# A change to a kernel

A Trainium2 kernel in Tile for eight cores. Each change is traced through the code before it is run; then its result is given, and at the end why.

## The inputs

From the reference program:

~~~python
kernel_name = 'mk_seq_preln_d2_jaxref_r4_504046'
~~~

The reference program's inputs, by name, type and shape, before any split over the cores:

~~~text
L0_attn_y_all: bfloat16 [4, 2048, 256]
L0_attn_Wq: bfloat16 [64, 256]
L0_attn_bq: bfloat16 [64]
L0_attn_Wk: bfloat16 [64, 256]
L0_attn_bk: bfloat16 [64]
L0_attn_Wv: bfloat16 [64, 256]
L0_attn_bv: bfloat16 [64]
L0_attn_Wo: bfloat16 [256, 64]
L0_attn_bo: bfloat16 [256]
L0_ffn_weight: bfloat16 [256, 256]
L0_ffn_bias: bfloat16 [256]
L1_attn_W_Q: bfloat16 [256, 256]
L1_attn_W_K: bfloat16 [256, 256]
L1_attn_W_V: bfloat16 [256, 256]
L1_attn_W_O: bfloat16 [256, 256]
L1_ffn_W_r: bfloat16 [256, 256]
L1_ffn_W_k: bfloat16 [256, 256]
L1_ffn_W_v: bfloat16 [256, 256]
L1_ffn_mu_r: bfloat16 [256]
L1_ffn_mu_k: bfloat16 [256]
~~~

## The kernel

This version passes the check below.

~~~python
import heapq
from contextlib import ExitStack
import ml_dtypes
import numpy as np
from concourse import bass, mybir
from concourse.libnrt import ArmIdentity, get_dma_mask_from_physical
BF = mybir.dt.bfloat16
F32 = mybir.dt.float32
ALU = mybir.AluOpType
AF = mybir.ActivationFunctionType
AX = mybir.AxisListType
TS = [256] * 8
NCH = len(TS)
BASE = [sum(TS[:i]) for i in range(NCH)]
KBS = [(c, o) for c in range(NCH) for o in range(TS[c] // 128)]
FAST = 6
BIG = 76.0
LSTAG = [0, 8000, 8000, 8000, 8000, 8000, 8000, 8000]
FDEF = [4, 5, 5, 6, 6, 6, 7, 7]
def run(streams):
    done, started, heap, seq = {}, {}, [], 0
    pend = dict(streams)
    while pend or heap:
        for nm in list(pend):
            fn, deps, dt = pend[nm]
            if all((d[2:] in started) if d.startswith("s:") else (d in done) for d in deps):
                t0 = max([0] + [started[d[2:]] if d.startswith("s:") else done[d] for d in deps]) + dt
                started[nm] = t0
                heapq.heappush(heap, (t0, seq, nm, fn()))
                seq += 1
                del pend[nm]
        t, _, nm, g = heapq.heappop(heap)
        try:
            dt = next(g)
            heapq.heappush(heap, (t + dt, seq, nm, g))
            seq += 1
        except StopIteration:
            done[nm] = t
def input_shard_spec():
    return {
        "L0_attn_y_all": (("core_a", "core_b"), None, None),
        "L1_attn_W_Q": ("hbm", None),
        "L1_attn_W_K": ("hbm", None),
        "L1_attn_W_V": ("hbm", None),
    }
def _tables():
    bf = ml_dtypes.bfloat16
    t = {}
    p = np.arange(128)
    t["ident"] = np.eye(128, dtype=np.float32).astype(bf)
    for L in sorted(set(TS)):
        o = L // 2
        mk = np.zeros((2, 128, L // 128, o), np.float32)
        mq = np.zeros((2, o // 128, 128, L), np.float32)
        for h in range(2):
            kpos = np.concatenate([h * o + np.arange(o), (1 - h) * o + np.arange(o)])
            qpos = h * o + np.arange(o)
            ok = kpos[:, None] <= qpos[None, :]
            mk[h] = np.where(ok, 0.0, -1e30).reshape(L // 128, 128, o).transpose(1, 0, 2)
            mq[h] = np.where(ok.T, 0.0, -1e30).reshape(o // 128, 128, L)
        t[f"mk{L}"] = mk.astype(bf)
        t[f"mq{L}"] = mq.astype(bf)
    t["negk"] = np.where(p[:, None] <= p[None, :], 0.0, -1e30).astype(bf)
    t["negtri"] = np.tile(np.where(p[None, :] <= p[:, None], 0.0, -1e30), (1, 4)).astype(bf)
    theta = (1.0 / np.float32(10000.0) ** (np.arange(0, 16, 2, dtype=np.float32) / np.float32(16))).astype(np.float32)
    ang = np.outer(np.arange(2048, dtype=np.float32), theta).astype(np.float32)
    ang = np.concatenate([ang, ang], -1)
    co = np.tile(np.cos(ang).astype(np.float32).T, (8, 1)).reshape(128, NCH, 1, TS[0])
    si = np.tile(np.sin(ang).astype(np.float32).T, (8, 1)).reshape(128, NCH, 1, TS[0])
    t["cs"] = np.concatenate([co, si], 2).reshape(128, NCH, 2 * TS[0]).astype(bf)
    sel = np.zeros((128, 68), np.float32)
    hm = np.zeros((128, 4), np.float32)
    for r in range(128):
        hm[r, (r % 64) // 16] = 1
        if r < 64:
            sel[r, 64 + r // 16] = 1
        else:
            sel[r, (r - 64) // 16] = 1
    t["sel1"] = sel.astype(bf)
    t["hm"] = hm
    sel0 = np.zeros((65, 65), np.float32)
    sel0[:64, 64] = 1
    t["sel0"] = sel0.astype(bf)
    oh = np.zeros((128, 8, 512), np.float32)
    for j in range(4):
        oh[64 + j, j, :] = 1
        oh[j, 4 + j, :] = 1
    t["oh"] = oh.astype(bf)
    return t
def kernel(tc, ins, outs):
    nc = tc.nc
    dve, act, pool, pe, sp = nc.vector, nc.scalar, nc.gpsimd, nc.tensor, nc.sync
    EP = mybir.EngineType.Pool
    ES = mybir.EngineType.SP
    out = outs[0]
    a0 = {k[len("L0_attn_"):]: v for k, v in ins.items() if k.startswith("L0_attn_")}
    f0 = {k[len("L0_ffn_"):]: v for k, v in ins.items() if k.startswith("L0_ffn_")}
    a1 = {k[len("L1_attn_"):]: v for k, v in ins.items() if k.startswith("L1_attn_")}
    f1 = {k[len("L1_ffn_"):]: v for k, v in ins.items() if k.startswith("L1_ffn_")}
    tabs = {k: nc.inline_tensor(np.ascontiguousarray(v), name="tab_" + k) for k, v in _tables().items()}
    inv = {}
    for k in range(128):
        a = ArmIdentity(k, n=128)
        inv[a.logical] = a.pa
    with ExitStack() as es:
        cp = es.enter_context(tc.sbuf_pool(name="const", bufs=1))
        wp = es.enter_context(tc.sbuf_pool(name="work", bufs=2))
        w1 = es.enter_context(tc.sbuf_pool(name="work1", bufs=2))
        pw = es.enter_context(tc.sbuf_pool(name="pexp", bufs=4))
        dp = es.enter_context(tc.tile_pool(name="dram", bufs=1, space=bass.MemoryType.DRAM))
        psS = es.enter_context(tc.psum_pool(name="psS", bufs=2))
        psA = es.enter_context(tc.psum_pool(name="psA", bufs=1))
        psL = es.enter_context(tc.psum_pool(name="psL", bufs=2))
        psP = es.enter_context(tc.psum_pool(name="psP", bufs=1))
        def ct(shape, dt, name):
            return cp.tile(shape, dt, name=name)
        def psum(stream):
            pl = psL if stream == "L" else psP
            def mm():
                return pl.tile([128, 512], F32, name="mm" + stream, tag="mm")
            def mmb():
                return pl.tile([128, 1024], BF, name="mmb" + stream, tag="mm")
            return mm, mmb
        def scratch(stream, nf, nb_):
            pf = es.enter_context(tc.sbuf_pool(name="f" + stream, bufs=nf))
            pb = es.enter_context(tc.sbuf_pool(name="b" + stream, bufs=nb_))
            def tf(n, name):
                return pf.tile([128, 512], F32, name=name + stream, tag="f")[:, 0:n]
            def tb(n, name):
                return pb.tile([128, 512], BF, name=name + stream, tag="b")[:, 0:n]
            return tf, tb
        mmL, mmbL = psum("L")
        mmP, mmbP = psum("P")
        tfL, tbL = scratch("L", 4, 6)
        tfP, tbP = scratch("P", 1, 10)
        tfF, tbF = scratch("F", 2, 4)
        h_sp = sp.partition_id() % 2
        y = a0["y_all"]
        xin = [ct([128, TS[c] // 128, 256], BF, f"xin{c}") for c in range(NCH)]
        def load_x(c):
            o = TS[c] // 2
            nb = o // 128
            sp.dma_start(out=xin[c][:, 0:nb, :],
                         in_=y[0, bass.ds(h_sp * o + BASE[c], o), :].rearrange("(i p) d -> p i d", p=128))
            sp.dma_start(out=xin[c][:, nb:2 * nb, :],
                         in_=y[0, bass.ds(h_sp * (-o) + (BASE[c] + o), o), :].rearrange("(i p) d -> p i d", p=128))
        def ldw(name, shape, src, e, dt=BF):
            t_ = ct(shape, dt, "raw_" + name)
            e.dma_start(out=t_[:], in_=src)
            return t_
        def wfull(w):
            return w[:, :].rearrange("(i p) d -> p i d", p=128)
        load_x(0)
        warm = ct([1, 2], F32, "warm")
        dve.memset(warm[:], 0.0)
        act.activation(warm[:], warm[:], AF.Exp)
        wkq = ct([128, 256], BF, "raw_kq")
        act.dma_start(out=wkq[0:64, :], in_=a0["Wk"][:, :])
        act.dma_start(out=wkq[64:128, :], in_=a0["Wq"][:, :])
        ident = ldw("ident", [128, 128], tabs["ident"][:, :], act)
        wv0 = ldw("v0", [64, 256], a0["Wv"][:, :], act)
        wo0 = ldw("o0", [128, 2, 64], a0["Wo"][:, :].rearrange("(i p) d -> p i d", p=128), act)
        bk0b = ldw("bk0", [64, 1], a0["bk"].rearrange("(p o) -> p o", o=1), pool)
        bq0b = ldw("bq0", [64, 1], a0["bq"].rearrange("(p o) -> p o", o=1), pool)
        bv0b = ldw("bv0", [64, 1], a0["bv"].rearrange("(p o) -> p o", o=1), pool)
        bo0b = ct([65, 256], BF, "bo0b")
        pool.dma_start(out=bo0b[64:65, :], in_=a0["bo"].rearrange("(o d) -> o d", o=1))
        f0w = ldw("f0w", [128, 2, 256], wfull(f0["weight"]), pool)
        biasW = ct([128, 256], BF, "biasW")
        dve.memset(biasW[:], 0.0)
        pool.dma_start(out=biasW[0:1, :], in_=f0["bias"].rearrange("(o d) -> o d", o=1))
        MQ = ct([128, 256], BF, "MQ")
        MK = {}
        for L in sorted(set(TS)):
            MK[L] = ct([128, L // 128, L // 2], BF, f"MK{L}")
        def load_mk(L):
            sp.dma_start(out=MK[L][:], in_=tabs[f"mk{L}"][bass.ds(h_sp, 1), :, :, :].rearrange("o p j q -> p (o j) q"))
        sp.dma_start(out=MQ[:], in_=tabs["mq256"][bass.ds(h_sp, 1), 0, :, :].rearrange("o p k -> p (o k)"))
        load_mk(256)
        load_x(1)
        sel0 = ldw("sel0", [65, 65], tabs["sel0"][:, :], sp)
        w1k = ldw("w1k", [128, 256], a1["W_K"][:, :], sp)
        w1q = ldw("w1q", [128, 256], a1["W_Q"][:, :], sp)
        w1v = ldw("w1v", [128, 256], a1["W_V"][:, :], sp)
        hm = ldw("hm", [128, 4], tabs["hm"][:, :], sp, F32)
        CS = ct([128, NCH, 2 * TS[0]], BF, "CS")
        sp.dma_start(out=CS[:, 0:2, :], in_=tabs["cs"][:, 0:2, :])
        KZ = [ct([128, 8, TS[c]], BF, f"KZ{c}") for c in range(NCH)]
        sp.dma_start(out=KZ[0][:], in_=tabs["oh"][:, :, 0:TS[0]])
        negtri = ldw("negtri", [128, 512], tabs["negtri"][:, :], sp)
        negk = ldw("negk", [128, 128], tabs["negk"][:, :], sp)
        sel1 = ldw("sel1", [128, 68], tabs["sel1"][:, :], sp)
        sp.dma_start(out=KZ[1][:], in_=tabs["oh"][:, :, 0:TS[1]])
        load_x(2)
        sp.dma_start(out=CS[:, 2:NCH, :], in_=tabs["cs"][:, 2:NCH, :])
        w1o = ldw("w1o", [128, 2, 256], wfull(a1["W_O"]), sp)
        wr = ldw("wr", [128, 2, 256], wfull(f1["W_r"]), sp)
        wk = ldw("wk", [128, 2, 256], wfull(f1["W_k"]), sp)
        wv = ldw("wv", [128, 2, 256], wfull(f1["W_v"]), sp)
        mub = ct([128, 2, 2], BF, "mub")
        sp.dma_start(out=mub[:, 0, :], in_=f1["mu_r"].rearrange("(k p) -> p k", p=128), allow_slow_non_contiguous=True)
        sp.dma_start(out=mub[:, 1, :], in_=f1["mu_k"].rearrange("(k p) -> p k", p=128), allow_slow_non_contiguous=True)
        for c in range(2, NCH):
            sp.dma_start(out=KZ[c][:], in_=tabs["oh"][:, :, 0:TS[c]])
        for c in range(3, NCH):
            load_x(c)
        KT0 = [ct([65, TS[c]], BF, f"KT0_{c}") for c in range(NCH)]
        QT0 = [ct([65, TS[c] // 2], BF, f"QT0_{c}") for c in range(NCH)]
        V0 = [ct([128, TS[c] // 128, 65], BF, f"V0_{c}") for c in range(NCH)]
        VA = [ct([128, TS[c] // 128, 8, 17], BF, f"VA{c}") for c in range(NCH)]
        QG0 = [ct([68, TS[c]], BF, f"QG0_{c}") for c in range(NCH)]
        QG1 = [ct([128, TS[c]], BF, f"QG1_{c}") for c in range(NCH)]
        XT = [ct([128, 2, 2, TS[c] // 2], BF, f"XT{c}") for c in range(NCH)]
        XH = [ct([128, 256], F32, f"XH{c}") for c in range(NCH)]
        X2 = [ct([128, TS[c] // 256, 256], F32, f"X2_{c}") for c in range(NCH)]
        CT = [ct([128, TS[c] + 1], BF, f"CT{c}") for c in range(NCH)]
        RC = [ct([128, 2, max(TS[c] // 2 + 1, 129)], BF, f"RC{c}") for c in range(NCH)]
        SBG = [c >= NCH - 2 for c in range(NCH)]
        GB = [ct([128, 8, TS[c]], BF, f"GB{c}") if SBG[c] else dp.tile([8, 128, TS[c]], BF, name=f"GB{c}") for c in range(NCH)]
        SUM1 = ct([128, NCH, 2, 16], F32, "SUM1")
        dve.memset(SUM1[:], 1.0)
        SUM0 = ct([128, NCH, 2], F32, "SUM0")
        dve.memset(SUM0[:], 1.0)
        km0 = [ct([65, 1], F32, f"km0_{c}") for c in range(NCH)]
        km1 = [ct([68, 1], F32, f"km1_{c}") for c in range(NCH)]
        ones128 = ct([128, 128], BF, "ones128")
        nhalf = ct([128, 4], F32, "nhalf")
        dve.memset(ones128[:], 1.0)
        dve.memset(nhalf[:], -0.5)
        Wo0 = ct([65, 257], BF, "Wo0")
        bvp = ct([64, 65], BF, "bvp")
        mn0 = ct([128, 65], BF, "mn0")
        mxn = ct([128, 68], BF, "mxn")
        dve.memset(Wo0[0:64, 256:257], 0.0)
        dve.memset(Wo0[64:65, 256:257], 1.0)
        dve.memset(bvp[:], 0.0)
        dve.memset(mn0[:], 0.0)
        dve.memset(mxn[:], 0.0)
        def init_chunk(e, c):
            e.memset(KT0[c][64:65, :], 1.0)
            e.memset(V0[c][:, :, 64:65], 1.0)
            e.memset(VA[c][:, :, :, 16:17], 1.0)
            e.memset(QG1[c][0:64, :], 0.0)
        init_chunk(dve, 0)
        for c in range(NCH):
            dve.memset(XH[c][:], 0.0)
        dve.memset(CT[0][:, 0:1], 0.0)
        bk0 = ct([64, 1], F32, "bk0")
        bq0 = ct([64, 1], F32, "bq0")
        bq8 = ct([64, 1], F32, "bq8")
        def tr(outap, inap):
            n = inap.shape[0]
            pe.transpose(outap, inap, ident[0:n, 0:n])
        K20 = float(2 ** 20 + 1)
        MAG = float(1.5 * 2 ** 14)
        Wkq = ct([128, 2, 128], BF, "Wkq")
        Wv0 = ct([128, 2, 64], BF, "Wv0")
        Wf0 = ct([128, 2, 256], BF, "Wf0")
        def prep_l0():
            act.copy(bk0[:], bk0b[:])
            act.copy(bq0[:], bq0b[:])
            act.activation(bq8[:], bq0b[:], AF.Copy, scale=0.125)
            ps = mmbL()
            for k in range(2):
                tr(ps[:, k * 128:(k + 1) * 128], wkq[:, k * 128:(k + 1) * 128])
            for k in range(2):
                tr(ps[:, 256 + k * 64:256 + (k + 1) * 64], wv0[:, k * 128:(k + 1) * 128])
            for k in range(2):
                tr(ps[0:64, 512 + k * 128:512 + (k + 1) * 128], wo0[:, k, :])
            act.copy(Wkq[:].rearrange("p k d -> p (k d)"), ps[:, 0:256])
            act.copy(Wv0[:].rearrange("p k d -> p (k d)"), ps[:, 256:384])
            act.copy(Wo0[0:64, 0:256], ps[0:64, 512:768])
        def prep_l0b():
            act.copy(bvp[:, 64:65], bv0b[:])
            ps = mmL()
            pe.matmul(ps[0:65, 0:256], bvp[:], Wo0[0:64, 0:256], start=True, stop=True)
            dve.tensor_tensor(Wo0[64:65, 0:256], ps[64:65, 0:256], bo0b[64:65, :], ALU.add)
            src = f0w[:].rearrange("p i d -> p (i d)")
            q0 = tfL(512, "q0")
            q1 = tfL(512, "q1")
            q2 = tfL(512, "q2")
            fo = tbL(512, "fo")
            act.activation(q0, src, AF.Copy, scale=K20)
            dve.tensor_tensor(q1, q0, src, ALU.subtract)
            dve.tensor_tensor(q2, q0, q1, ALU.subtract)
            dve.tensor_scalar(fo, q2, MAG, MAG, ALU.add, ALU.subtract)
            ps = mmbL()
            for k in range(2):
                for i in range(2):
                    tr(ps[:, k * 256 + i * 128:k * 256 + (i + 1) * 128], fo[:, i * 256 + k * 128:i * 256 + (k + 1) * 128])
            dve.tensor_scalar(Wf0[:].rearrange("p k d -> p (k d)"), ps[:, 0:512], 448.0, -448.0, ALU.min, ALU.max)
        W1 = {}
        def prep_qkv():
            for nm, raw, sc in (("k", w1k, 1.0), ("q", w1q, 0.25), ("v", w1v, 1.0)):
                ps = mmbP()
                for k in range(2):
                    tr(ps[:, k * 128:(k + 1) * 128], raw[:, k * 128:(k + 1) * 128])
                W = ct([128, 2, 128], BF, "W1" + nm)
                act.activation(W[:].rearrange("p k d -> p (k d)"), ps[:, 0:256], AF.Copy, scale=sc)
                W1[nm] = W
                if nm != "v":
                    R = ct([128, 2, 128], BF, "W1r" + nm)
                    s4 = ps[:, 0:256].rearrange("p (kh t d) -> p kh t d", t=2, d=8)
                    d4 = R[:].rearrange("p k (h t d) -> p (k h) t d", t=2, d=8)
                    act.activation(d4[:, :, 0, :], s4[:, :, 1, :], AF.Copy, scale=-sc)
                    act.activation(d4[:, :, 1, :], s4[:, :, 0, :], AF.Copy, scale=sc)
                    W1[nm + "r"] = R
        def tr_full(raw):
            ps = mmbP()
            for k in range(2):
                for i in range(2):
                    tr(ps[:, k * 256 + i * 128:k * 256 + (i + 1) * 128], raw[:, i, k * 128:(k + 1) * 128])
            return ps
        WF = {}
        mu = ct([128, 2, 2], F32, "mu")
        omu = ct([128, 2, 2], F32, "omu")
        def prep_f():
            pool.tensor_copy(mu[:], mub[:])
            pool.tensor_scalar(omu[:], mu[:], -1.0, 1.0, ALU.mult, ALU.add)
            ps = tr_full(w1o)
            WOT = ct([128, 2, 256], BF, "WOT")
            act.copy(WOT[:].rearrange("p k d -> p (k d)"), ps[:, 0:512])
            WF["o"] = WOT
            for nm, raw, mi in (("r", wr, 0), ("k", wk, 1)):
                ps = tr_full(raw)
                A = ct([128, 2, 256], BF, "WA" + nm)
                B = ct([128, 2, 256], BF, "WB" + nm)
                for k in range(2):
                    act.activation(A[:, k, :], ps[:, k * 256:(k + 1) * 256], AF.Copy, scale=mu[:, mi, k:k + 1])
                    act.activation(B[:, k, :], ps[:, k * 256:(k + 1) * 256], AF.Copy, scale=omu[:, mi, k:k + 1])
                WF[nm + "A"], WF[nm + "B"] = A, B
            ps = tr_full(wv)
            Wv_ = ct([128, 2, 256], BF, "WvT")
            act.activation(Wv_[:].rearrange("p k d -> p (k d)"), ps[:, 0:512], AF.Copy, scale=0.5)
            WF["v"] = Wv_
        def LN(src, n, tag, engs, odt=BF):
            st = wp.tile([128, n, 6], F32, name=f"st_{tag}{n}")
            mv = wp.tile([128, n, 2], F32, name=f"mv_{tag}{n}")
            rs = wp.tile([128, n], F32, name=f"rs_{tag}{n}")
            o = tfL(512, "ln_" + tag) if odt == F32 else w1.tile([128, n * 256], BF, name=f"ln_{tag}{n}")
            o = o[:, 0:n * 256].rearrange("p (i d) -> p i d", d=256)
            for i in range(n):
                dve.bn_stats(st[:, i, :], src[:, i, :])
                dve.bn_aggr(mv[:, i, :], st[:, i, :])
            pool.tensor_scalar(rs[:], mv[:, :, 1], 1e-5, None, ALU.add)
            pool.tensor_tensor(rs[:], rs[:], nhalf[:, 0:n], ALU.pow)
            if "g" in engs or "a" in engs:
                nb = wp.tile([128, n], F32, name=f"nb_{tag}{n}")
                dve.scalar_tensor_tensor(nb[:], mv[:, :, 0], -1.0, rs[:], ALU.mult, ALU.mult)
            for i in range(n):
                if engs[i] == "v":
                    dve.tensor_scalar(o[:, i, :], src[:, i, :], mv[:, i, 0:1], rs[:, i:i + 1], ALU.subtract, ALU.mult)
                elif engs[i] == "g":
                    pool.tensor_scalar(o[:, i, :], src[:, i, :], rs[:, i:i + 1], nb[:, i:i + 1], ALU.mult, ALU.add)
                else:
                    act.activation(o[:, i, :], src[:, i, :], AF.Identity, bias=nb[:, i:i + 1], scale=rs[:, i:i + 1])
            return o
        def transp(src, n, ps):
            for i in range(n):
                for k in range(2):
                    tr(ps[:, (k * n + i) * 128:(k * n + i + 1) * 128], src[:, i, k * 128:(k + 1) * 128])
        def emit_main(coll):
            semi = [0]
            def newsem():
                semi[0] += 1
                return coll.sems[semi[0] - 1]
            def rank_of(arm):
                return arm.logical % 8
            def target(arm, r):
                return inv[arm.logical - arm.logical % 8 + r]
            def send(arm, dst_rank, dst_ap, src_ap, sem):
                pa = target(arm, dst_rank)
                mask = get_dma_mask_from_physical(arm.pa.phys, pa.phys)
                coll.remote_dma(dst_ap, src_ap, remote_sem=sem, pid=pa.pnc, routing_id=pa.rid, dma_engine_mask=mask)
                return bin(mask).count("1")
            lastF = []
            xhs = [newsem() for _ in range(NCH)]
            def L0(c):
                T = TS[c]
                O = T // 2
                nb = T // 128
                no = O // 128
                fast = c < FAST
                x = xin[c]
                xn = LN(x, nb, "a", "va" if fast else "vv")
                yield 2500 if nb == 2 else 4000
                ps = mmbL()
                transp(xn, nb, ps)
                xT = w1.tile([128, 2, T], BF, name=f"xT0_{T}")
                dve.tensor_copy(xT[:].rearrange("p k t -> p (k t)"), ps[:, 0:2 * T])
                yield 1000
                pa = mmL()
                for k in range(2):
                    pe.matmul(pa[0:64, 0:T], Wkq[:, k, 0:64], xT[:, k, :], start=k == 0, stop=k == 1, skip_group_check=True)
                for k in range(2):
                    pe.matmul(pa[0:64, T:T + O], Wkq[:, k, 64:128], xT[:, k, 0:O], start=False, stop=k == 1, skip_group_check=True)
                for i in range(nb):
                    for k in range(2):
                        pe.matmul(pa[:, T + O + i * 64:T + O + (i + 1) * 64], xT[:, k, i * 128:(i + 1) * 128], Wv0[:, k, :],
                                  start=False, stop=(k == 1), skip_group_check=True)
                vsrc = pa[:, T + O:T + O + nb * 64].rearrange("p (i d) -> p i d", d=64)
                if fast:
                    act.activation(KT0[c][0:64, :], pa[0:64, 0:T], AF.Identity, bias=bk0[:])
                    act.activation(QT0[c][0:64, :], pa[0:64, T:T + O], AF.Identity, bias=bq8[:], scale=0.125)
                    act.copy(V0[c][:, :, 0:64], vsrc)
                else:
                    dve.tensor_scalar(KT0[c][0:64, :], pa[0:64, 0:T], bk0[:], None, ALU.add)
                    dve.tensor_scalar(QT0[c][0:64, :], pa[0:64, T:T + O], bq0[:], 0.125, ALU.add, ALU.mult)
                    dve.tensor_copy(V0[c][:, :, 0:64], vsrc)
                yield 1500
                sq = w1.tile([64, 384], BF, name="sq0")
                pool.tensor_tensor(sq[:, 0:T], KT0[c][0:64, :], KT0[c][0:64, :], ALU.mult)
                if c > 0:
                    pool.tensor_tensor(sq[:, T:T + O], QT0[c][0:64, :], QT0[c][0:64, :], ALU.mult)
                pn = mmL()
                pe.matmul(pn[0:65, 0:T], sel0[0:64, :], sq[:, 0:T], start=True, stop=True, skip_group_check=True)
                kl = wp.tile([65, 1], F32, name="kl0")
                if c == 0:
                    dve.reduce_max(km0[c][64:65, :], pn[64:65, 0:T], AX.X)
                    exact0(c, 0)
                else:
                    pe.matmul(pn[0:65, T:T + O], sel0[0:64, :], sq[:, T:T + O], start=False, stop=True, skip_group_check=True)
                    dve.reduce_max(kl[64:65, :], pn[64:65, 0:T], AX.X)
                    dve.tensor_tensor(km0[c][64:65, :], kl[64:65, :], km0[c - 1][64:65, :], ALU.max)
                    kb_ = wp.tile([65, 1], F32, name="kb0")
                    dve.tensor_scalar(kb_[64:65, :], km0[c][64:65, :], -1.0 / 16, BIG, ALU.mult, ALU.add)
                    dve.tensor_scalar(QT0[c][64:65, :], pn[64:65, T:T + O], -4.0, kb_[64:65, :], ALU.mult, ALU.add)
                yield 2000
                kbs = [kb for kb in KBS if kb[0] <= c]
                per = 512 // O
                av = mmL()
                for g0 in range(0, len(kbs), per):
                    grp = kbs[g0:g0 + per]
                    S = mmL()
                    for s, (cc, j) in enumerate(grp):
                        st = s == 0
                        if cc == c:
                            pe.matmul(S[:, s * O:(s + 1) * O], ident[:], MK[T][:, j, :], start=st, stop=False, skip_group_check=True)
                            st = False
                        pe.matmul(S[:, s * O:(s + 1) * O], KT0[cc][:, j * 128:(j + 1) * 128], QT0[c][:], start=st, stop=True,
                                  skip_group_check=True)
                    P = tbL(512, "P0")
                    act.activation(P[:, 0:len(grp) * O], S[:, 0:len(grp) * O], AF.Exp)
                    for s, (cc, j) in enumerate(grp):
                        pe.matmul(av[0:65, 0:O], V0[cc][:, j, :], P[:, s * O:(s + 1) * O],
                                  start=(g0 + s == 0), stop=(g0 + s == len(kbs) - 1))
                    yield 900 if g0 + per < len(kbs) else 1700
                cx = wp.tile([65, 256], BF, name="cx0")
                if fast:
                    act.copy(cx[:, 0:O], av[0:65, 0:O])
                else:
                    dve.tensor_copy(cx[:, 0:O], av[0:65, 0:O])
                x1 = w1.tile([128, no, 256], F32, name=f"x1_{no}")
                for i in range(no):
                    po = mmL()
                    pe.matmul(po[:, 0:257], cx[:, i * 128:(i + 1) * 128], Wo0[:], start=True, stop=True)
                    rc_ = wp.tile([128, 1], F32, name="rc0")
                    dve.reciprocal(rc_[:], po[:, 256:257])
                    dve.tensor_copy(SUM0[:, c, i:i + 1], po[:, 256:257])
                    dve.scalar_tensor_tensor(x1[:, i, :], po[:, 0:256], rc_[:], x[:, i, :], ALU.mult, ALU.add)
                yield 2000
                xf = LN(x1, no, "b", ("a" if fast else "v") * no, F32).rearrange("p i d -> p (i d)")
                W = no * 256
                yield 2500
                qd, xq = tfL(W, "qd"), tbL(W, "xq")
                dve.scalar_tensor_tensor(qd, xf, K20, xf, ALU.mult, ALU.subtract)
                dve.scalar_tensor_tensor(qd, xf, K20, qd, ALU.mult, ALU.subtract)
                dve.tensor_scalar(xq, qd, MAG, MAG, ALU.add, ALU.subtract)
                yield 1300 if no == 1 else 2000
                ps = mmbL()
                transp(xq.rearrange("p (i d) -> p i d", d=256), no, ps)
                xqT = tbL(2 * O, "xqT")
                dve.tensor_scalar(xqT, ps[:, 0:2 * O], 448.0, -448.0, ALU.min, ALU.max)
                yield 900
                pf = mmL()
                for i in range(no):
                    for k in range(2):
                        pe.matmul(pf[:, i * 256:(i + 1) * 256], xqT[:, k * O + i * 128:k * O + (i + 1) * 128], Wf0[:, k, :],
                                  start=(k == 0 and i == 0), stop=False, skip_group_check=True)
                    pe.matmul(pf[:, i * 256:(i + 1) * 256], ones128[:], biasW[:], start=False, stop=True, skip_group_check=True)
                dve.tensor_tensor(X2[c][:].rearrange("p i d -> p (i d)"), x1[:].rearrange("p i d -> p (i d)"), pf[:, 0:W], ALU.add)
                yield 1000
                xn2 = LN(X2[c], no, "c", ("a" if fast else "v") * no)
                yield 2300
                ps = mmbL()
                transp(xn2, no, ps)
                xs = tbL(2 * O, "xs")
                if fast:
                    act.copy(xs, ps[:, 0:2 * O])
                else:
                    dve.tensor_copy(xs, ps[:, 0:2 * O])
                yield 900
                xs3 = xs.rearrange("p (k t) -> p k t", k=2)
                sem = newsem()
                for arm in tc.SwitchCoreId([EP], n=128):
                    r = rank_of(arm)
                    h = r % 2
                    n = 0
                    for d in (r, r ^ 1):
                        n += send(arm, d, XT[c][:, h, :, :], xs3, sem)
                    coll.wait_inc(sem, n, acquire=[XT[c][:]], expected_ns=1500)
                    cc = c if h == 0 else c + 1
                    if cc < NCH:
                        send(arm, r ^ 1, XH[cc][0:1, :], X2[c][127:128, no - 1, :], xhs[cc])
                    if h == 1 or c > 0:
                        coll.wait_inc(xhs[c], 16, acquire=[XH[c][0:1, :]], expected_ns=1500)
                yield 2200
            def exact0(c, t):
                pe_ = mmL()
                pe.matmul(pe_[:, 0:256], ident[:], MQ[:], start=True, stop=False)
                pe.matmul(pe_[:, 0:256], QT0[c][0:64, 0:128], KT0[c][0:64, :], start=False, stop=True)
                m0_ = wp.tile([128, 1], F32, name="m0_")
                dve.tensor_reduce(mn0[:, 64:65], pe_[:, 0:256], AX.X, ALU.max, negate=True)
                pm_ = mmL()
                pe.matmul(pm_[0:65, 0:128], mn0[:], ident[:], start=True, stop=True)
                dve.tensor_copy(QT0[c][64:65, 0:128], pm_[64:65, 0:128])
            def P1(c):
                T = TS[c]
                xt = XT[c]
                psl = slice(BASE[c], BASE[c] + T)
                nb = T // 128
                fast = c < FAST
                def rope(a, b):
                    ps = mmP()
                    n = 0
                    for w, o in ((a, 0), (b, T)):
                        for k in range(2):
                            pe.matmul(ps[:, o:o + T], W1[w][:, k, :], xt[:, :, k, :], start=n == 0, stop=k == 1, skip_group_check=True)
                            n += 1
                    t = tbP(512, "t")
                    dve.tensor_tensor(t, ps[:], CS[:, c, :], ALU.mult)
                    return t[:, 0:T], t[:, T:2 * T]
                t1, t2 = rope("k", "kr")
                kr = tbP(T, "krot")
                dve.tensor_tensor(kr, t1, t2, ALU.add)
                yield 1500
                for j in range(4):
                    if c == 0:
                        dve.tensor_scalar(KZ[c][0:64, j, :], kr[0:64, :], hm[0:64, j:j + 1], None, ALU.mult)
                        if j < 3:
                            act.activation(KZ[c][64:128, 4 + j, :], kr[64:128, :], AF.Copy, scale=hm[64:128, j:j + 1])
                        else:
                            pool.tensor_scalar(KZ[c][64:128, 4 + j, :], kr[64:128, :], hm[64:128, j:j + 1], 1.0, ALU.mult, ALU.mult)
                    else:
                        sp.dma_start(out=KZ[c][16 * j:16 * j + 16, j, :], in_=kr[16 * j:16 * j + 16, :])
                        sp.dma_start(out=KZ[c][64 + 16 * j:64 + 16 * j + 16, 4 + j, :], in_=kr[64 + 16 * j:64 + 16 * j + 16, :])
                t1, t2 = rope("q", "qr")
                dve.tensor_tensor(QG0[c][0:64, :], t1[0:64, :], t2[0:64, :], ALU.add)
                dve.tensor_tensor(QG1[c][64:128, :], t1[64:128, :], t2[64:128, :], ALU.add)
                yield 1500
                pv = mmP()
                for i in range(nb):
                    sl, bi = (i * 128) // (T // 2), (i * 128) % (T // 2)
                    for k in range(2):
                        pe.matmul(pv[:, i * 128:(i + 1) * 128], xt[:, sl, k, bi:bi + 128], W1["v"][:, k, :],
                                  start=(i == 0 and k == 0), stop=k == 1, skip_group_check=True)
                vsrc = pv[:, 0:T].rearrange("p (i h d) -> p i h d", h=8, d=16)
                if fast:
                    act.copy(VA[c][:, :, :, 0:16], vsrc)
                else:
                    dve.tensor_copy(VA[c][:, :, :, 0:16], vsrc)
                yield 700
                ksq, qsq = tbP(T, "ksq"), tbP(T, "qsq")
                pool.tensor_tensor(ksq, kr, kr, ALU.mult)
                pk = mmP()
                pe.matmul(pk[0:68, 0:T], sel1[:], ksq, start=True, stop=True, skip_group_check=True)
                yield 600
                if c == 0:
                    dve.reduce_max(km1[c][:], pk[0:68, 0:T], AX.X)
                    yield 1500
                    for t in range(nb):
                        exact1(c, t)
                        yield 2500
                    return
                kl = wp.tile([68, 1], F32, name="kl1")
                dve.reduce_max(kl[:], pk[0:68, 0:T], AX.X)
                dve.tensor_tensor(km1[c][:], kl[:], km1[c - 1][:], ALU.max)
                kb_ = wp.tile([68, 1], F32, name="kb1")
                dve.tensor_scalar(kb_[:], km1[c][:], -1.0 / 8, BIG, ALU.mult, ALU.add)
                pool.tensor_tensor(qsq[0:64, :], QG0[c][0:64, :], QG0[c][0:64, :], ALU.mult)
                pool.tensor_tensor(qsq[64:128, :], QG1[c][64:128, :], QG1[c][64:128, :], ALU.mult)
                pe.matmul(pk[0:68, T:2 * T], sel1[:], qsq, start=False, stop=True, skip_group_check=True)
                if fast:
                    act.activation(QG0[c][64:68, :], pk[64:68, T:2 * T], AF.Identity, bias=kb_[64:68, :], scale=-2.0)
                else:
                    dve.tensor_scalar(QG0[c][64:68, :], pk[64:68, T:2 * T], -2.0, kb_[64:68, :], ALU.mult, ALU.add)
                dve.tensor_scalar(QG1[c][0:4, :], pk[0:4, T:2 * T], -2.0, kb_[0:4, :], ALU.mult, ALU.add)
                yield 2200
            def exact1(c, t):
                last = BASE[c] // 128 + t
                mx = None
                for kb in range(last + 1):
                    kc, ki = KBS[kb]
                    ko = ki * 128
                    S = psS.tile([128, 1024], F32, name="S")
                    for g in range(2):
                        if kb == last:
                            pe.matmul(S[:, g * 512:(g + 1) * 512], ident[:], negtri[:], start=True, stop=False, skip_group_check=True)
                        rows = slice(g * 64, g * 64 + 64)
                        Q = QG0[c] if g == 0 else QG1[c]
                        for j in range(4):
                            pe.matmul(S[:, g * 512 + j * 128:g * 512 + (j + 1) * 128], Q[rows, t * 128:(t + 1) * 128],
                                      KZ[kc][rows, g * 4 + j, ko:ko + 128],
                                      start=(kb != last and j == 0), stop=True, skip_group_check=True)
                    mb = wp.tile([128, 8], F32, name="mx")
                    dve.tensor_reduce(mb[:], S[:].rearrange("p (g k) -> p g k", k=128), AX.X, ALU.max)
                    if mx is None:
                        mx = mb
                    else:
                        m2 = wp.tile([128, 8], F32, name="mx2")
                        dve.tensor_tensor(m2[:], mx[:], mb[:], ALU.max)
                        mx = m2
                dve.tensor_scalar(mxn[:, 64:68], mx[:, 0:4], -1.0, None, ALU.mult)
                dve.tensor_scalar(mxn[:, 0:4], mx[:, 4:8], -1.0, None, ALU.mult)
                pm = mmP()
                pe.matmul(pm[0:68, 0:128], mxn[:], ident[:], start=True, stop=True)
                dve.tensor_copy(QG0[c][64:68, t * 128:(t + 1) * 128], pm[64:68, 0:128])
                dve.tensor_copy(QG1[c][0:4, t * 128:(t + 1) * 128], pm[0:4, 0:128])
            def A1(c):
                T = TS[c]
                nqb = T // 128
                b0 = BASE[c] // 128
                cb = w1.tile([128, nqb, 128], BF, name=f"cb{nqb}")
                nkb = b0 + nqb
                hp = 1024 // T
                hb = 512 // T
                def unit(av, kb, h0, ob, first):
                    r = kb - b0
                    off = 128 * r if r > 0 else 0
                    w = T - off
                    kc, ki = KBS[kb]
                    g = h0 // 4
                    rows = slice(0, 68) if g == 0 else slice(0, 128)
                    Q = QG0[c] if g == 0 else QG1[c]
                    S = psS.tile([128, 1024], F32, name="S")
                    for i in range(hp):
                        st = i % hb == 0
                        if r >= 0 and c == 0:
                            pe.matmul(S[:, i * T:i * T + 128], ident[:], negk[:], start=st, stop=False, skip_group_check=True)
                            st = False
                        pe.matmul(S[:, i * T:i * T + w], KZ[kc][rows, h0 + i, ki * 128:ki * 128 + 128], Q[rows, off:], start=st, stop=True,
                                  skip_group_check=True)
                    P = pw.tile([128, 1024], BF, name="P", tag="P")
                    P3 = P[:].rearrange("p (i q) -> p i q", i=hp)
                    act.activation(P3[:, :, 0:w], S[:].rearrange("p (i q) -> p i q", i=hp)[:, :, 0:w], AF.Exp)
                    if r >= 0 and c > 0:
                        pool.affine_select(P3[:, :, 0:128], P3[:, :, 0:128], pattern=[[0, hp], [1, 128]],
                                           compare_op=ALU.is_ge, fill=0.0, base=0, channel_multiplier=-1)
                    def avs():
                        for i in range(hp):
                            for qb in range(off // 128, nqb):
                                o = ob(h0 + i, qb)
                                pe.matmul(av[:, o:o + 17], P3[:, i, qb * 128 - off:(qb + 1) * 128 - off], VA[kc][:, ki, h0 + i, :],
                                          start=(first and i == 0 and qb == 0),
                                          stop=(kb == nkb - 1), skip_group_check=True)
                    avq.append(avs)
                    if len(avq) > 2:
                        avq.pop(0)()
                avq = []
                def finish(av, s):
                    while avq:
                        avq.pop(0)()
                    a4 = av[:].rearrange("p (b d) -> p b d", d=17)
                    dve.tensor_copy(SUM1[:, c, s, :], a4[:, :, 16])
                    rc_ = wp.tile([128, 16], F32, name="rc1")
                    dve.reciprocal(rc_[:], SUM1[:, c, s, :])
                    H = 4 if T == 512 else 8
                    dst = cb[:].rearrange("p q (g h d) -> p g q h d", h=H, d=16)[:, s if T == 512 else 0]
                    dve.tensor_tensor(dst, a4[:, :, 0:16].rearrange("p (q h) d -> p q h d", h=H),
                                      rc_[:].rearrange("p (q h o) -> p q h o", h=H, o=1).broadcast_to([128, 16 // H, H, 16]), ALU.mult)
                if T == 512:
                    for g in range(2):
                        av = psA.tile([128, 272], F32, name="av")
                        for kb in range(nkb):
                            for pr in range(2):
                                unit(av, kb, g * 4 + pr * 2, lambda h, qb: (qb * 4 + h % 4) * 17, kb == 0 and pr == 0)
                                yield 930
                        finish(av, g)
                else:
                    av = psA.tile([128, 272], F32, name="av")
                    for kb in range(nkb):
                        for g in range(2):
                            unit(av, kb, g * 4, lambda h, qb: (qb * 8 + h) * 17, kb == 0 and g == 0)
                            yield 930
                    finish(av, 0)
                ps = mmbP()
                for qb in range(nqb):
                    tr(ps[:, qb * 128:(qb + 1) * 128], cb[:, qb, :])
                if c > 0:
                    pool.tensor_copy(CT[c][:, 0:1], CT[c - 1][:, TS[c - 1]:TS[c - 1] + 1])
                dve.tensor_copy(CT[c][:, 1:T + 1], ps[:, 0:T])
                sem = newsem()
                O = T // 2
                for arm in tc.SwitchCoreId([EP], n=128):
                    r = rank_of(arm)
                    h = r % 2
                    n = 0
                    for s in range(2):
                        n += send(arm, r - h + s, RC[c][:, h, 0:O + 1], CT[c][:, s * O:s * O + O + 1], sem)
                    coll.wait_inc(sem, n, acquire=[RC[c][:]], expected_ns=1500)
                yield 100
            def F(c):
                T = TS[c]
                O = T // 2
                no = O // 128
                n3 = no + 1
                W = no * 256
                x3 = w1.tile([128, n3, 256], F32, name=f"x3_{n3}")
                po = mmP()
                for i in range(no):
                    for s in range(2):
                        m_ = pe.matmul(po[:, i * 256:(i + 1) * 256], RC[c][:, s, 1 + i * 128:1 + (i + 1) * 128], WF["o"][:, s, :],
                                  start=(i == 0 and s == 0), stop=s == 1, skip_group_check=True)
                        if lastF and i == 0 and s == 0:
                            tc.add_manual_dep(m_.ins, lastF[-1].ins.name,
                                              mybir.DependencyInfo(mybir.DependencyClass.NoSync, mybir.DependencyReason.DATA), reason="order")
                for s in range(2):
                    pe.matmul(po[:, W:W + 256], RC[c][:, s, 0:128], WF["o"][:, s, :], start=False, stop=s == 1, skip_group_check=True)
                dve.tensor_tensor(x3[:, 0:no, :].rearrange("p i d -> p (i d)"), po[:, 0:W], X2[c][:].rearrange("p i d -> p (i d)"), ALU.add)
                dve.tensor_tensor(x3[:, no, :], po[:, W:W + 256], XH[c][:], ALU.add)
                yield 1200
                xn = LN(x3, n3, "d", "v" * n3)
                yield 3300
                ps = mmbP()
                transp(xn, n3, ps)
                xt = wp.tile([128, 2, O + 1], BF, name=f"xt3_{O}")
                p4 = ps[:, 0:2 * n3 * 128].rearrange("p (k t) -> p k t", k=2)
                dve.tensor_copy(xt[:, :, 1:O + 1], p4[:, :, 0:O])
                dve.tensor_copy(xt[:, :, 0:1], p4[:, :, O:O + 1])
                yield 1200
                pk = mmP()
                for fb in range(2):
                    n = 0
                    for A, o in (("kA", 1), ("kB", 0)):
                        for k in range(2):
                            pe.matmul(pk[:, fb * O:(fb + 1) * O], WF[A][:, k, fb * 128:(fb + 1) * 128], xt[:, k, o:o + O],
                                      start=(fb == 0 and n == 0), stop=n == 3, skip_group_check=True)
                            n += 1
                pr = pk[:, 2 * O:2 * O + W]
                for i in range(no):
                    n = 0
                    for A, o in (("rA", 1), ("rB", 0)):
                        for k in range(2):
                            pe.matmul(pr[:, i * 256:(i + 1) * 256], xt[:, k, o + i * 128:o + (i + 1) * 128], WF[A][:, k, :],
                                      start=False, stop=n == 3, skip_group_check=True)
                            n += 1
                rk, k2 = tbF(2 * O, "rk"), tbF(2 * O, "k2")
                dve.tensor_scalar(rk, pk[:, 0:2 * O], 0.0, None, ALU.max)
                dve.tensor_tensor(k2, rk, rk, ALU.mult)
                yield 1600
                th, ot = tfF(W, "th"), tbF(W, "ot")
                act.activation(th, pr[:, 0:W], AF.Tanh, scale=0.5)
                yield 1000
                pv = mmP()
                for i in range(no):
                    for fb in range(2):
                        m_ = pe.matmul(pv[:, i * 256:(i + 1) * 256], k2[:, fb * O + i * 128:fb * O + (i + 1) * 128], WF["v"][:, fb, :],
                                  start=(i == 0 and fb == 0), stop=fb == 1, skip_group_check=True)
                lastF.append(m_)
                dve.scalar_tensor_tensor(th, th, 1.0, pv[:, 0:W], ALU.add, ALU.mult)
                dve.tensor_tensor(ot, th, x3[:, 0:no, :].rearrange("p i d -> p (i d)"), ALU.add)
                yield 1500
                sem = newsem()
                for arm in tc.SwitchCoreId([EP, ES], n=128):
                    r = rank_of(arm)
                    send(arm, 0, GB[c][:, r, :] if SBG[c] else GB[c][r], ot, sem)
                    if r == 0:
                        n = sum(bin(get_dma_mask_from_physical(target(arm, s).phys, arm.pa.phys)).count("1") for s in range(8))
                        coll.wait_inc(sem, n, acquire=[GB[c][:]], expected_ns=2500)
                        for b in range(4):
                            dst = out[b, BASE[c]:BASE[c] + T, :].rearrange("(h i p) d -> h p i d", h=2, p=128)
                            for hh in range(2):
                                if SBG[c]:
                                    if no == 1:
                                        if hh == 0:
                                            sp.dma_start(out=dst.rearrange("h p i d -> p (h i) d"), in_=GB[c][:, 2 * b:2 * b + 2, :])
                                    else:
                                        sp.dma_start(out=dst[hh], in_=GB[c][:, 2 * b + hh, :].rearrange("p (i d) -> p i d", d=256))
                                else:
                                    sp.dma_start(out=dst[hh], in_=GB[c][2 * b + hh].rearrange("p (i d) -> p i d", d=256))
            def once(fn):
                fn()
                yield 100
            def init_rest():
                for c in range(1, NCH):
                    init_chunk(dve, c)
            run(dict(
                [("W0", (lambda: once(prep_l0), [], 0)), ("W0b", (lambda: once(prep_l0b), ["W0"], 2000)),
                 ("W1", (lambda: once(prep_qkv), ["W0b"], 4000)), ("I", (lambda: once(init_rest), ["W0b"], 1000)),
                 ("WF", (lambda: once(prep_f), ["P0"], 0))]
                + [(f"L{c}", (lambda c=c: L0(c), [f"s:L{c - 1}"] if c else ["W0"], LSTAG[c])) for c in range(NCH)]
                + [(f"P{c}", (lambda c=c: P1(c), [f"L{c}", "W1"], 0)) for c in range(NCH)]
                + [(f"A{c}", (lambda c=c: A1(c), [f"P{c}"] + ([f"A{c - 1}"] if c else []), 300)) for c in range(NCH)]
                + [(f"F{c}", (lambda c=c: F(c), [f"A{c}", "WF"] + ([f"F{c - 1}"] if c else []) + ([f"s:A{FDEF[c]}"] if FDEF[c] > c else []), 2500)) for c in range(NCH)]))
        shared = [t_[:] for t_ in XT + XH + RC + GB]
        with tc.collective(replica_groups=[list(range(8))], sems=4 * NCH, shared_outs=shared) as coll:
            emit_main(coll)
~~~

## The check

Each version is built for the chip and then run in the instruction-level simulator with its race detector on. The run must end, and the outputs must be finite and agree with the reference within bounds. A version can fail by a data race, a semaphore race, a deadlock, NaN or inf, wrong values, a read of memory that it has not written, or a refusal by the build. The simulator fills memory that was never written with NaN and refuses most reads of bytes that still belong to an earlier tile. Tile gives a tile its slot at its first write; tiles of one tag take their slots in the order in which the code first writes them, while other ready work may be reordered; a deadlock over slots is found when the kernel is built.

## Change 1, to the kernel above

~~~diff
--- before.py
+++ after.py
@@ -106,9 +106,9 @@
         cp = es.enter_context(tc.sbuf_pool(name="const", bufs=1))
         wp = es.enter_context(tc.sbuf_pool(name="work", bufs=2))
         w1 = es.enter_context(tc.sbuf_pool(name="work1", bufs=2))
-        pw = es.enter_context(tc.sbuf_pool(name="pexp", bufs=4))
+        pw = es.enter_context(tc.sbuf_pool(name="pexp", bufs=8))
         dp = es.enter_context(tc.tile_pool(name="dram", bufs=1, space=bass.MemoryType.DRAM))
-        psS = es.enter_context(tc.psum_pool(name="psS", bufs=2))
+        psS = es.enter_context(tc.psum_pool(name="psS", bufs=4))
         psA = es.enter_context(tc.psum_pool(name="psA", bufs=1))
         psL = es.enter_context(tc.psum_pool(name="psL", bufs=2))
         psP = es.enter_context(tc.psum_pool(name="psP", bufs=1))
@@ -592,18 +592,18 @@
                 for kb in range(last + 1):
                     kc, ki = KBS[kb]
                     ko = ki * 128
-                    S = psS.tile([128, 1024], F32, name="S")
+                    mb = wp.tile([128, 8], F32, name="mx")
                     for g in range(2):
+                        S = psS.tile([128, 512], F32, name="S")
                         if kb == last:
-                            pe.matmul(S[:, g * 512:(g + 1) * 512], ident[:], negtri[:], start=True, stop=False, skip_group_check=True)
+                            pe.matmul(S[:], ident[:], negtri[:], start=True, stop=False, skip_group_check=True)
                         rows = slice(g * 64, g * 64 + 64)
                         Q = QG0[c] if g == 0 else QG1[c]
                         for j in range(4):
-                            pe.matmul(S[:, g * 512 + j * 128:g * 512 + (j + 1) * 128], Q[rows, t * 128:(t + 1) * 128],
+                            pe.matmul(S[:, j * 128:(j + 1) * 128], Q[rows, t * 128:(t + 1) * 128],
                                       KZ[kc][rows, g * 4 + j, ko:ko + 128],
                                       start=(kb != last and j == 0), stop=True, skip_group_check=True)
-                    mb = wp.tile([128, 8], F32, name="mx")
-                    dve.tensor_reduce(mb[:], S[:].rearrange("p (g k) -> p g k", k=128), AX.X, ALU.max)
+                        dve.tensor_reduce(mb[:, g * 4:g * 4 + 4], S[:].rearrange("p (g k) -> p g k", k=128), AX.X, ALU.max)
                     if mx is None:
                         mx = mb
                     else:
@@ -622,7 +622,7 @@
                 b0 = BASE[c] // 128
                 cb = w1.tile([128, nqb, 128], BF, name=f"cb{nqb}")
                 nkb = b0 + nqb
-                hp = 1024 // T
+                hp = 512 // T
                 hb = 512 // T
                 def unit(av, kb, h0, ob, first):
                     r = kb - b0
@@ -632,7 +632,7 @@
                     g = h0 // 4
                     rows = slice(0, 68) if g == 0 else slice(0, 128)
                     Q = QG0[c] if g == 0 else QG1[c]
-                    S = psS.tile([128, 1024], F32, name="S")
+                    S = psS.tile([128, 512], F32, name="S")
                     for i in range(hp):
                         st = i % hb == 0
                         if r >= 0 and c == 0:
@@ -640,7 +640,7 @@
                             st = False
                         pe.matmul(S[:, i * T:i * T + w], KZ[kc][rows, h0 + i, ki * 128:ki * 128 + 128], Q[rows, off:], start=st, stop=True,
                                   skip_group_check=True)
-                    P = pw.tile([128, 1024], BF, name="P", tag="P")
+                    P = pw.tile([128, 512], BF, name="P", tag="P")
                     P3 = P[:].rearrange("p (i q) -> p i q", i=hp)
                     act.activation(P3[:, :, 0:w], S[:].rearrange("p (i q) -> p i q", i=hp)[:, :, 0:w], AF.Exp)
                     if r >= 0 and c > 0:
@@ -654,7 +654,7 @@
                                           start=(first and i == 0 and qb == 0),
                                           stop=(kb == nkb - 1), skip_group_check=True)
                     avq.append(avs)
-                    if len(avq) > 2:
+                    if len(avq) > 4:
                         avq.pop(0)()
                 avq = []
                 def finish(av, s):
@@ -679,9 +679,9 @@
                 else:
                     av = psA.tile([128, 272], F32, name="av")
                     for kb in range(nkb):
-                        for g in range(2):
-                            unit(av, kb, g * 4, lambda h, qb: (qb * 8 + h) * 17, kb == 0 and g == 0)
-                            yield 930
+                        for g in range(8 // hp):
+                            unit(av, kb, g * hp, lambda h, qb: (qb * 8 + h) * 17, kb == 0 and g == 0)
+                            yield 480
                     finish(av, 0)
                 ps = mmbP()
                 for qb in range(nqb):
~~~

### Trace

1. The diff, in order.
   - Pools: `pexp` goes from 4 to 8 buffers, `psS` from 2 to 4.
   - `exact1`: `mb` is created before the `g` loop. `S` becomes one [128, 512] tile per `g`. The reduce moves inside the loop and writes `mb[:, g * 4:g * 4 + 4]`.
   - `A1`: `hp = 512 // T`.
   - `unit`: `S` and `P` shrink to 512 columns, and the backlog test becomes `len(avq) > 4`.
   - Loop: `range(8 // hp)`, `g * hp`, and `yield 480`.
   - Touched: tags `S`, `P`, `mx`; the `av` bank; the host-side emission order. No semaphore is created or removed.

2. Space. `S` was 1024 fp32 = 4 KiB = two banks, twice. It is now 512 fp32 = 2 KiB = one bank, four times. PSUM totals psS 4, psA 1, psL 2 and psP 1, which is 8 banks both before and after. `P` was 4 × 2048 bytes = 8192 per partition and is now 8 × 1024 = 8192. `mx` keeps its shape. Space is unchanged.

3. `exact1` indices. It is called only under `if c == 0:`, with t = 0 and 1, so `last` is 0 or 1.
   - t=0, kb=0=last, g=0: `negtri` (512 columns) with `start=True` fills `S[:]`. Four matmuls then add at columns 0, 128, 256 and 384 with `start` False, since `kb != last` is false.
   - g=1: a new `S`, the same mask, and rows 64 to 127 with KZ indices 4 to 7.
   - t=1, kb=0: no mask. j=0 carries `start=True`, clearing that bank's bits; j=1..3 find them clear and overwrite. The Trainium skill says a start clears bits over the whole 2 KiB bank and a later matmul overwrites where the bit is clear. One tile is now one bank, so a single start per `g` suffices, as the old two starts did for two banks.
   All 512 columns are written before the reduce.

4. `mb`. `S[:].rearrange("p (g k) -> p g k", k=128)` is [128, 4, 128], and its maximum over X is [128, 4], matching the output slice. g=0 fills columns 0:4 and g=1 fills 4:8, the old layout. The readers `mx[:, 0:4]` and `mx[:, 4:8]` come after both. Is a half of `mb` read unwritten? `m2` and `mxn` sit after the `g` loop, so no.

5. `mx` slots, two of them. t=0 uses one. t=1 uses mb0 and mb1, with mb0 kept as `mx` until `m2`. The third `mx` tile waits for t=0's tile, whose last readers are the two `mxn` writes already emitted. At most two are live, so the slots suffice.

6. `A1` heads. T=256 for all chunks, so hp=2 and hb=2, and `range(4)` gives h0 = 0, 2, 4, 6. Inside `unit`, `g = h0 // 4` is 0, 0, 1, 1, so heads 0..3 use rows 0:68 with QG0 and heads 4..7 use rows 0:128 with QG1. `h0 + i` covers 0..7 once each. The local `g` in `unit` does not disturb the loop's `g`.

7. Score writes.
   - c=0, kb=0, r=0, w=256: i=0 writes the mask at 0:128 with start, then scores at 0:256 without start. Columns 128:256 have clear bits and are overwritten. i=1 has `1 % 2 != 0`, so no start: mask at 256:384, then scores at 256:512. That is correct.
   - c=0, kb=1, r=1, off=128, w=128: columns 0:128 and 256:384 are written. The exp reads `[:, :, 0:w]`, exactly those.
   - c=4, kb=3, r=-5: w=256, i=0 starts, and i=1 overwrites the rest.
   - c=7, kb=15, r=1: w=128, then `affine_select` on `P3[:, :, 0:128]` with pattern [[0,2],[1,128]], which matches two heads. `P` is SBUF, legal for that engine.

8. Are unwritten `P` columns read when w=128? `avs` runs qb from off//128=1 and reads `(qb*128 - off)` = 0 to 128. All of those are written.

9. `av` accumulation. `first` is `kb == 0 and g == 0`, so only h0=0 at kb=0 starts, at i=0, qb=0, column 0. The list is popped from the front, so that unit's matmuls are emitted first. All others go to columns (qb*8+h)*17 with h up to 7; the last ends at 15*17+17 = 272. 272 fp32 = 1088 bytes, inside one bank, so one start serves. At c=0, kb=0, off=0, so both qb blocks are written; kb=1 adds only qb=1, as causality asks. `finish` drains the list before reading `av`, so all 16 groups are complete.

10. `P` slots against the longer backlog. After an append the list holds up to five, then one is popped, so unit n's `avs` is emitted at the end of unit n+4. The slot of P n is wanted again by P n+8, whose exp is emitted three units later. Could the last units of chunk c hold slots into chunk c+1? `finish` drains, and `A{c}` depends on `A{c - 1}`. With 8 slots and at most 5 tiles lacking readers, no cycle forms.

11. `S` slots. The only reader is the exp in the same unit (or the reduce in the same trip), emitted right after the writes. `exact1` belongs to P0 and A0 depends on P0. `av` in psA has one slot, but each chunk's `finish` reads precede the next chunk's first `av` matmul. These slots close.

12. Emission order. Per key block, time goes from 2 × 930 = 1860 to 4 × 480 = 1920, so A and F ends shift. L and P have no dependency on A, so their emission times among themselves are unchanged. Can the shift put a reader before its writer? F waits for `A{c}`, `WF`, `F{c-1}`; A waits for `P{c}` and `A{c-1}`, which covers `CT[c - 1]`, RC, QG, KZ and VA. KZ and VA of earlier chunks follow through the A chain. Every producer of what A and F read is named, save `init_rest`, which starts 1000 after `W0b`, ahead of `W1`.

13. `psP` has one slot, and P1 keeps `pk` across `yield 600`, as F keeps `pk` with `pr` across `yield 1600`. The shift can put A1's `mmbP` inside such a gap. Does that lock? A1's transpose waits for `pk`. P1's remaining work on `pk` needs `qsq`, `km1` and QG tiles, and F's needs `rk`, `th` and its own pool; none needs A1's transpose or anything after it. Independent ready work may go ahead, so `pk` is released and A1 follows.

14. Semaphores. 8 in `xhs` plus one each in L0, A1 and F for 8 chunks is 32 = `4 * NCH`. All cores run the same emission, and every block issues its sends before its waits, so the shifted order remains common to both sides of an exchange.

15. Bank sharing between engines. Exp reads one `S` bank while TensorE fills another of the four; each tile has its own bank, so halving creates no new shared bank.

16. Weighing. Shapes, starts, head coverage and slot counts all close. The riskiest item is the longer `avq` backlog over `P`, closed by `bufs=8` against a depth of five and by the drain in `finish`. The shifted order around the single `psP` slot is the remaining small doubt, since no printed dependency makes a cycle there. The forecast is that the version passes.

Verdict before the run: it passes the check (chance of passing: 89 in 100).

### Result

The version read memory that it had not written, or went out of bounds.

~~~text
concourse.bass_interp.WorkerFailure: Worker process crashed during simulation: 1 (exit code 1), 2 (exit code 1), 3 (exit code 1), 4 (exit code 1), 6 (exit code 1), 7 (exit code 1), 8 (exit code 1)
Worker 1 raised RuntimeError: Attempt to read data for psum tensor mmL_3709 (id: 104) accessed memory that's potentially conflicting with
- mmL_2352 (line 120, id: 71)
(The other workers' errors are in this exception's `raised`, and on stderr.)
~~~

## Trying a fix

The message says that a read for `mmL_3709` (id 104) met bytes of `mmL_2352` (line 120, id 71). It names no instruction; the likely one is a V matmul in `L0`. The group's only start writes `pa[0:64, 0:T]`, so it clears quadrants 0 and 1. V then writes all 128 partitions at columns 384:512 without start. On partitions 64 to 127 an older four-block `S` can have left those bits set, so the matmul adds, reading old bytes. The change left this code alone, but its new `psS` tiles and `yield 480` alter the schedule and, likely, which of two `psL` slots follows which tile. One repair is to clear all four quadrants first. Issuing V first, with one start, does so inside this tile. Other shared banks open on their full partition range.

~~~diff
--- before.py
+++ after.py
@@ -391,12 +391,12 @@
                 yield 1000
                 pa = mmL()
-                for k in range(2):
-                    pe.matmul(pa[0:64, 0:T], Wkq[:, k, 0:64], xT[:, k, :], start=k == 0, stop=k == 1, skip_group_check=True)
-                for k in range(2):
-                    pe.matmul(pa[0:64, T:T + O], Wkq[:, k, 64:128], xT[:, k, 0:O], start=False, stop=k == 1, skip_group_check=True)
                 for i in range(nb):
                     for k in range(2):
                         pe.matmul(pa[:, T + O + i * 64:T + O + (i + 1) * 64], xT[:, k, i * 128:(i + 1) * 128], Wv0[:, k, :],
-                                  start=False, stop=(k == 1), skip_group_check=True)
+                                  start=(i == 0 and k == 0), stop=(k == 1), skip_group_check=True)
+                for k in range(2):
+                    pe.matmul(pa[0:64, 0:T], Wkq[:, k, 0:64], xT[:, k, :], start=False, stop=k == 1, skip_group_check=True)
+                for k in range(2):
+                    pe.matmul(pa[0:64, T:T + O], Wkq[:, k, 64:128], xT[:, k, 0:O], start=False, stop=k == 1, skip_group_check=True)
                 vsrc = pa[:, T + O:T + O + nb * 64].rearrange("p (i d) -> p i d", d=64)
                 if fast:
~~~

The first V matmul now clears the bank on all 128 partitions. The second V block, K and Q touch disjoint columns, find clear bits at k=0 and add at k=1. Counts, slots and semaphores stay. The new risk is that the opening matmul waits for `Wv0` instead of `Wkq`, which queue order within the tile should cover. A different hidden fault in the shifted schedule is the remaining doubt, so a pass is likely. Chance of passing: 88 in 100.

The patched version passed the check.

The pass bears out that the start on `pa` was too narrow. It does not show which instruction read the old bytes, nor how the slots moved; the patched version was not run on a chip. The patch cures the fault: only the order inside `pa` changes, every line of change 1 stays, and the group now opens on the V operands. Giving V its own tile would also do, at one more `mm` slot use.

## Why change 1 failed

The Trainium skill gives the deciding rule: on trn2 a start clears written-bits over its 2 KiB bank only on the 32-partition quadrants it writes. Before the change, `pa` likely took slots whose last tile left columns 384 up clear on all quadrants, as `po` or `pf` does. By that rule a chip, with those bits set, would silently add stale values to V (not run).

The trace in hindsight. No step visited `pa` in `L0`. Step 3 quoted the rule as "a start clears bits over the whole 2 KiB bank" and dropped its other half, the quadrants written. Steps 7 and 9 checked starts only where all 128 partitions are written. Step 12 held that L emission times among themselves are unchanged. That holds for the order of emission, but it was taken to cover L completely: which of two `mm` slots comes free first can still move when the `A1` work around it changes. Comparing the partitions of the sole start with those of `pa[:, T + O + i * 64:...]` under `start=False` would have shown a result that depends on the bank's history.

One smaller slip: step 14 says sends precede waits, but `L0` sends `XH` after `coll.wait_inc(sem, n, ...)`; this is harmless, since that call only declares a count and holds no engine.

To carry over. When a change moves the schedule around shared PSUM slots, check in every accumulation tile, untouched ones included, that each partition quadrant of each 2 KiB bank written without start was first covered by a start in that tile on that bank and quadrant. Where it was not, and the bytes were not zeroed first, the result depends on what the bank held before.
